# A change to a kernel

A Trainium2 kernel in raw Bass. Each change is traced through the code before it is run; then its result is given, and at the end why.

## The inputs

From the reference program:

~~~python
kernel_name = 'mk_flamingo_gated_d2_seqx_r4_3807a4'
~~~

The reference program's inputs, by name, type and shape:

~~~text
x: float32 [16, 256, 256]
ctx_1024: float32 [16, 256, 256]
g_xattn: float32 [2]
g_ffn: float32 [2]
L0_xattn_Wq: float32 [256, 256]
L0_xattn_bq: float32 [256]
L0_xattn_Wk: float32 [256, 256]
L0_xattn_bk: float32 [256]
L0_xattn_Wv: float32 [256, 256]
L0_xattn_bv: float32 [256]
L0_xattn_Wo: float32 [256, 256]
L0_xattn_bo: float32 [256]
L0_ffn_gate_w: float32 [8, 256]
L0_ffn_w1: float32 [8, 256, 896]
L0_ffn_w2: float32 [8, 896, 256]
L0_ffn_w3: float32 [8, 256, 896]
L1_xattn_Wq: float32 [256, 256]
L1_xattn_bq: float32 [256]
L1_xattn_Wk: float32 [256, 256]
L1_xattn_bk: float32 [256]
L1_xattn_Wv: float32 [256, 256]
L1_xattn_bv: float32 [256]
L1_xattn_Wo: float32 [256, 256]
L1_xattn_bo: float32 [256]
L1_ffn_router_weight: float32 [16, 256]
L1_ffn_e_bias: float32 [16]
L1_ffn_gate_w: float32 [16, 128, 256]
L1_ffn_up_w: float32 [16, 128, 256]
L1_ffn_down_w: float32 [16, 256, 128]
L1_ffn_sh_gate_w: float32 [256, 256]
L1_ffn_sh_up_w: float32 [256, 256]
L1_ffn_sh_down_w: float32 [256, 256]
~~~

## The kernel

This version passes the check below. Parts that the changes do not touch are left out, as marked.

~~~python
import math
from contextlib import ExitStack
import numpy as np
import concourse.bass as bass
from concourse import mybir
F32 = mybir.dt.float32
F16 = mybir.dt.float16
U32 = mybir.dt.uint32
ACT = mybir.ActivationFunctionType
ALU = mybir.AluOpType
AX = mybir.AxisListType
P = 128
D = 256
KT = D // P
B, S = 16, 256
TT = S // P
NT = B * TT
# ... lines 18 to 20 left out
H, DH = 16, 16
SLOT = 32
GH = P // SLOT
G = H // GH
EPS = 1e-5
def flamingo_kernel(nc, a, out):
# ... lines 27 to 30 left out
    def hold(eng, counter, value):
        eng.wait_ge(counter, value)
# ... lines 33 to 44 left out
    psum = nc.alloc_psum_tensor("ps", [P, 8, 512], F32)
# ... lines 46 to 78 left out
    def layernorm_scale(tag):
        ve = sem(f"{tag}_var_eps")
        sq = sem(f"{tag}_sqrt")
        ch = sem(f"{tag}_rstd_chain")
        with nc.Block() as block:
            @block.vector
            def _(dve):
# ... lines 86 to 95 left out
                ):
                    step().then_inc(ch, 1)
                    n += 1
                    dve.wait_ge(ch, n)
# ... lines 100 to 103 left out
    PER = dict(xn=1, tx=1, tc=1, kp=1, qp=1, vp=1, k1t=1, q1t=1, k2t=1, q2t=2, sc=8, mx=8, av=4, ot=2, ont=1, y=1,
               xh=1, ch=1, kh=1, qh=1, vv=1, k1=1, q1=1, k2=1, ex=8, take=2, oh=1,
               xl=1, cl=1, kl=1, ql=1, q2=2, max=8, rd=2, on=2, ol=1, xnew=1, st=2, agg=2,
               krot=1, qrot=1, kf=1, qf=1, kdup=1, qdup=1, mask=8)
    rope_only = ("krot", "qrot", "kf", "qf")
    asem = {k: sem("a_" + k) for k in PER}
    ctx_in = [sem("a_ctx_in0"), sem("a_ctx_in1")]
    def attention(L):
# ... lines 112 to 114 left out
        causal_band = L == 1
        SPAN = 3 * P if causal_band else 2 * S
        xin = sb("ctx_in", [P, 2, TT, D], F32)
        xn = sb("xn", [P, 2, TT, D], F32)
        xT = sb("xT", [P, 2, KT, S], F16)
        cT = sb("cT", [P, 2, KT, S], F16)
        wk = sb("wk", [P, 2, KT, D], F16)
        wq = sb("wq", [P, 2, KT, D], F16)
        wv = sb("wv", [P, 2, KT, D], F16)
        wo = sb("wo", [P, 2, KT, D], F16)
        bk = sb("bk", [P, D], F16)
        bq = sb("bq", [P, D], F16)
        bo = sb("bo", [P, D], F16)
        ones = sb("ones", [P, P], F16)
        kT1 = sb("kT1", [P, TT, H, SLOT], F16)
        kT2 = sb("kT2", [P, TT, H, SLOT], F16)
        qT1 = sb("qT1", [P, TT, H, SLOT], F16)
        qT2 = sb("qT2", [P, 2, TT, H, SLOT], F16)
# ... lines 133 to 141 left out
        oT = sb("oT", [P, 2, KT, S], F16)
        stt = sb("row_stats", [P, TT, 6], F32)
        if causal_band:
            kf = sb("k_rotated", [P, TT, D], F32)
            kr = sb("k_swapped", [P, TT, D], F32)
            qf = sb("q_rotated", [P, TT, D], F32)
# ... lines 148 to 186 left out
        with nc.Block() as block:
            @block.sync
            def _(sp):
                for i, k in enumerate(("wk", "wq", "wv", "wo")):
                    width = 2 * D if i < 2 else D
                    sp.dma_start(wld[:, i, :, 0:width], a[f"L{L}_{k}"].rearrange("p k n -> p k n")).then_inc(wl[i], 16)
                for i, k in enumerate(("bk", "bq")):
                    sp.dma_start(bcol[:, i, :], a[f"L{L}_{k}"]).then_inc(bl, 16)
                for p0 in (0, SLOT):
                    sp.dma_start(brow[p0:p0 + 1, :], a[f"L{L}_bo"]).then_inc(bl, 16)
                sp.dma_start(bvc[:, :], a[f"L{L}_bv"]).then_inc(bl, 16)
# ... lines 198 to 204 left out
            def _(pool):
# ... lines 206 to 208 left out
                pool.memset(ones[:, :], 1.0).then_inc(b_set, 1)
# ... lines 210 to 252 left out
            def _(act):
                A = nc.scalar.activation
                act.wait_ge(bl, 16 * 5)
                A(brep[:, :, :, :], bcol[:, :, :].unsqueeze(3).broadcast_to([P, 2, G, P]), ACT.Copy).then_inc(b_rep, 1)
                for i in range(4):
# ... lines 258 to 261 left out
                    src = heads16[i] if i < 2 else plain[i - 2]
# ... lines 263 to 267 left out
                    else:
                        A(dst, src, ACT.Copy).then_inc(w_hi, 1)
                act.wait_ge(b_set, 1)
                act.wait_ge(b_T, 1)
                for i, t in enumerate((bk, bq)):
                    A(by_head(bhi[:, i, :]), bias_rows[i], ACT.Copy)
                    A(by_head(t[0:1, :]), bias_rows[i][0:1], ACT.Copy)
                act.wait_ge(bo_sum, 1)
                A(bo[0:1, :], brow[0:1, :], ACT.Copy)
                A(bhi[SLOT:SLOT + 1, 2, :], brow[SLOT:SLOT + 1, :], ACT.Copy).then_inc(b_hi, 1)
                if causal_band:
                    act.wait_ge(r_T, 1)
                    for i, t in enumerate((cos, sin)):
                        A(t[:, :, :], psum[:, 1, i * 2 * P:(i + 1) * 2 * P].rearrange("p (t n) -> p t n", t=TT)[:, :, 0:DH],
                          ACT.Copy)
            @block.vector
            def _(dve):
                V = nc.vector
                dve.wait_ge(wl[3], 16)
                V.tensor_scalar(wld[:, 3, :, 0:D], wld[:, 3, :, 0:D], gate[:, 2 * L:2 * L + 1], None, ALU.mult)\
                 .then_inc(w_sc, 1)
                for i in range(4):
                    dve.wait_ge(w_hi, i + 1)
                    src = heads16[i] if i < 2 else plain[i - 2]
                    if i < 2:
                        for c in range(KT):
                            V.tensor_tensor(split[i][:, 1, c], src[:, c], split[i][:, 0, c], ALU.subtract)
                    else:
                        V.tensor_tensor(split[i][:, 1], src, split[i][:, 0], ALU.subtract)
                dve.wait_ge(bl, 16 * 5)
                dve.wait_ge(bo_mm, 1)
                for p0 in (0, SLOT):
                    row = brow[p0:p0 + 1, :]
                    last = V.scalar_tensor_tensor(row, row, gate[p0:p0 + 1, 2 * L:2 * L + 1],
# ... lines 302 to 304 left out
                for i, t in enumerate((bk, bq)):
                    V.tensor_tensor(by_head(t[SLOT:SLOT + 1, :]), bias_rows[i][SLOT:SLOT + 1],
                                    by_head(bhi[SLOT:SLOT + 1, i, :]), ALU.subtract)
                V.tensor_tensor(bo[SLOT:SLOT + 1, :], brow[SLOT:SLOT + 1, :], bhi[SLOT:SLOT + 1, 2, :], ALU.subtract)
        pro.close()
        waited_for = {}
        def need(eng, name, m, k=0):
            if 0 <= m < B:
                value = (m if name in rope_only else B * L + m) * PER[name] + k + 1
                if waited_for.get((eng, name), 0) < value:
                    waited_for[eng, name] = value
                    eng.wait_ge(asem[name], value)
        def need_latest(eng, *events):
            for name, m, k in events:
                if 0 <= m < B:
                    need(eng, name, m, k)
                    return
# ... lines 322 to 326 left out
        with nc.Block() as block:
            @block.sync
            def _(sp):
                for m in range(B):
                    need(sp, "tc", m - 2)
                    sp.dma_start(xin[:, m % 2, :, :], ctx_dram[m, :, :, :]).then_inc(ctx_in[m % 2], 16)
            @block.tensor
            def _(pe):
                mm = nc.tensor.matmul
                def input_transposes(m, bank, src, counter):
                    for c in range(KT):
                        for t in range(TT):
# ... lines 339 to 355 stand in the diff
                            last = nc.tensor.transpose(
                                half16[bank - 4][:, i * S + t * P:i * S + (t + 1) * P],
                                src[:, t, g * GH:(g + 1) * GH, :].rearrange("p h r -> p (h r)"), ident16[:, :])
                    last.then_inc(asem[counter], 1)
                def scores_and_maxima(i, s):
                    scoring, maxing = 0 <= i < B, 0 <= i + 1 < B
                    g, jp = step(s)
                    ja = [2 * jp, 2 * jp + 1]
                    jb = [2 * (1 - jp), 2 * (1 - jp) + 1]
                    u, w_ = i % 3, (i + 1) % 3
                    if scoring:
                        need(pe, "k1", i)
                        need(pe, "q1", i)
                        need(pe, "k2", i)
                        need(pe, "q2", i, g // 2)
                        need_latest(pe, ("ex", i, s - 1) if s else ("ex", i - 1, 7))
                    if maxing:
                        need(pe, "k1", i + 1)
                        need(pe, "q1", i + 1)
                        need_latest(pe, ("max", i + 1, s - 1) if s else ("max", i, 7))
                        if causal_band:
                            for b_ in range(2):
                                mm(MX[:, b_, 0:SPAN], ident16[:, :], masks[:, :], start=True, stop=False)
                    def score(kt, second):
                        q0 = kt * P if causal_band else 0
                        c0 = kt * S
                        for b_, j in enumerate(ja):
                            r = slice(j * SLOT, (j + 1) * SLOT)
                            lhs, rhs = (K2[:, u], Q2[:, :, :]) if second else (K1[:, u], Q1[:, u])
                            last = mm(SC[:, b_, c0:c0 + S - q0], lhs[r, g, kt * P:(kt + 1) * P], rhs[r, g, q0:S],
                                      start=not second, stop=second, tile_position=(j * SLOT, 0))
                        if kt == TT - 1 and second:
                            last.then_inc(asem["sc"], 1)
                    def maximum(t):
                        k1_ = (t + 1) * P if causal_band else S
                        c0 = t * P if causal_band else t * S
                        for b_, j in enumerate(jb):
                            r = slice(j * SLOT, (j + 1) * SLOT)
                            last = mm(MX[:, b_, c0:c0 + k1_], Q1[r, w_, g, t * P:(t + 1) * P], K1[r, w_, g, 0:k1_],
                                      start=not causal_band, stop=t == TT - 1 or not causal_band, tile_position=(j * SLOT, 0))
                        if t == TT - 1:
                            last.then_inc(asem["mx"], 1)
# ... lines 398 to 404 left out
                def values(i, g):
                    need(pe, "mask", i, 2 * g + 1)
                    need(pe, "vv", i)
                    need_latest(pe, ("take", i, g // 2 - 1) if g >= 2 else ("take", i - 1, 1))
                    for kt in range(TT):
                        q0 = kt * P if causal_band else 0
                        for j in range(GH):
                            last = mm(psum[j * SLOT:(j + 1) * SLOT, 6, (g % 2) * S + q0:(g % 2 + 1) * S],
                                      v[:, i % 4, kt, g * GH + j, :], pr[:, g % 2, j, kt * S:(kt + 1) * S - q0],
                                      start=kt == 0, stop=kt == TT - 1, tile_position=(0, j * SLOT))
                    last.then_inc(asem["av"], 1)
                def tokens_of_o(m, t):
                    need(pe, "take", m, 1)
                    if t:
                        need(pe, "on", m, 0)
                    else:
                        need(pe, "xnew", m - 1)
                    for g in range(G):
                        last = nc.tensor.transpose(psum[:, 7, g * P:(g + 1) * P], o[:, g, t * P:(t + 1) * P],
                                                   ident32[:, :])
                    last.then_inc(asem["ot"], 1)
                def columns_of_o(m):
                    need(pe, "on", m, 1)
                    for c in range(KT):
                        for t in range(TT):
# ... lines 430 to 465 stand in the diff
                                need(pe, "k1", i + 2)
# ... lines 467 to 472 stand in the diff
                                need_latest(pe, ("cl", i + 3, 0), ("q2", i, 1), ("vv", i + 2, 0))
                                slot_transposes(5, kT2, range(G), "k2t")
                            if x3:
# ... lines 476 to 512 stand in the diff
                def exp(i, s):
                    g, jp = step(s)
                    need(act, "sc", i, s)
                    need_latest(act, ("av", i, g - 2) if g >= 2 else ("av", i - 1, g + 2))
                    A(pr[:, g % 2, 2 * jp:2 * jp + 2, :], SC[:, :, 0:SPAN], ACT.Exp,
                      scale=1.0 / math.sqrt(DH)).then_inc(asem["ex"], 1)
                def upper(dst, bank, counter):
                    A(dst, psum[:, bank, :].rearrange("p (c s) -> p c s", c=KT), ACT.Copy).then_inc(asem[counter], 1)
                def heads_of(t):
                    return t.rearrange("p t (h d) -> p (t h) d", d=DH)
                def slots_of(t):
                    return t.rearrange("p t h r -> p (t h) r")
                def take(m, k):
                    need(act, "av", m, 2 * k + 1)
                    need(act, "ot", m - 1, 1)
# ... lines 528 to 546 stand in the diff
                             .then_inc(asem["k1"], 1)
                        if s == 2:
                            if x3:
                                need(act, "tc", i + 3)
                                need(act, "vp", i + 2)
                                upper(cT[:, 0], 5, "ch")
                            if x2:
                                need(act, "q1t", i + 2)
                                A(Q1[:, (i + 2) % 3], half16[0].rearrange("p (g s) -> p g s", g=G), ACT.Copy)\
                                 .then_inc(asem["q1"], 1)
                        if s == 3 and x2:
                            need(act, "k2t", i + 2)
                            A(K2[:, (i + 2) % 3], half16[1].rearrange("p (g s) -> p g s", g=G), ACT.Copy)\
                             .then_inc(asem["k2"], 1)
                        if s == 4:
                            if x3 and not causal_band:
# ... lines 563 to 571 stand in the diff
                                A(slots_of(kT1)[:, :, 0:DH], heads_of(kf), ACT.Copy).then_inc(asem["kh"], 1)
                            if x3 and not causal_band:
                                need(act, "qp", i + 3)
# ... lines 575 to 594 stand in the diff
                    need(pool, "tx", m - 2)
                    for t in range(TT):
                        nt = m * TT + t
                        last = pool.tensor_scalar(xn[:, m % 2, t, :], x[:, nt, :], rstd[:, nt:nt + 1],
                                                  nmr[:, nt:nt + 1], ALU.mult, ALU.add)
                    last.then_inc(asem["xn"], 1)
                def mask(i, s):
                    g, jp = step(s)
                    need(pool, "ex", i, s)
                    blocks = pr[:, g % 2, 2 * jp:2 * jp + 2, :].rearrange("p j (b n) -> p j b n", n=P)
                    if causal_band:
# ... lines 606 to 609 left out
                        nc.gpsimd.affine_select(one, one, [[0, 2], [-1, P]], ALU.is_ge, 0.0, base=0,
                                                channel_multiplier=1).then_inc(asem["mask"], 1)
                    else:
                        two = blocks[:, :, 0:4:3, :]
                        pool.tensor_tensor(two, two, half[:, :].unsqueeze(1).unsqueeze(1).broadcast_to([P, 2, 2, P]),
                                           ALU.mult).then_inc(asem["mask"], 1)
                kslots = [t.rearrange("p t h r -> p (t h) r") for t in (kT1, kT2)]
                def copies_of_k(m):
                    need(pool, "kh", m)
                    need(pool, "k1t", m - 1)
                    pool.tensor_copy(kslots[0][:, :, DH:SLOT], kslots[0][:, :, 0:DH]).then_inc(asem["kdup"], 1)
                    if causal_band:
                        need(pool, "k2t", m - 1)
                        pool.tensor_tensor(kslots[1][:, :, 0:DH], kf[:, :, :].rearrange("p t (h d) -> p (t h) d", d=DH),
                                           kslots[0][:, :, 0:DH], ALU.subtract).then_inc(asem["kl"], 1)
                def copies_of_q(m):
                    need(pool, "qh", m)
                    need(pool, "q2t", m - 2, 1)
                    first = qT1[:, :, :, :].rearrange("p t h r -> p (t h) r")
                    second = qT2[:, m % 2].rearrange("p t h r -> p (t h) r")
                    pool.tensor_copy(second[:, :, 0:DH], first[:, :, 0:DH]).then_inc(asem["qdup"], 1)
                    if causal_band:
                        pool.tensor_tensor(first[:, :, DH:SLOT], qf[:, :, :].rearrange("p t (h d) -> p (t h) d", d=DH),
                                           first[:, :, 0:DH], ALU.subtract).then_inc(asem["ql"], 1)
# ... lines 634 to 641 stand in the diff
                        x3 = 0 <= i + 3 < B
# ... lines 643 to 655 stand in the diff
                def maximum(m, s):
                    g, jp = step(s)
                    need(dve, "mx", m, s)
                    h0 = g * GH + 2 * (1 - jp)
                    if causal_band:
                        for t in range(TT):
                            last = V.tensor_reduce(qT2[:, m % 2, t, h0:h0 + 2, DH], MX[:, :, t * P:(2 * t + 1) * P],
                                                   AX.X, ALU.max, negate=True)
                    else:
                        last = V.tensor_reduce(qT2[:, m % 2, :, h0:h0 + 2, DH].rearrange("p t h -> p h t"),
                                               MX.rearrange("p h (t k) -> p h t k", t=TT), AX.X, ALU.max, negate=True)
                    last.then_inc(asem["max"], 1)
                def lower(dst, bank, hi, counter):
                    V.tensor_tensor(dst, psum[:, bank, :].rearrange("p (c s) -> p c s", c=KT), hi, ALU.subtract)\
                     .then_inc(asem[counter], 1)
                def rotate(m, bank, f_, r_, proj, counter):
                    need(dve, proj, m)
                    by_head = psum[:, bank, :].rearrange("p (t h d) -> p t h d", t=TT, d=DH)
# ... lines 674 to 680 left out
                    V.tensor_tensor(r4[:, :, :, h8:DH], by_head[:, :, :, 0:h8], table(sin, h8, DH), ALU.mult)\
                     .then_inc(asem[counter], 1)
                def reciprocals(m, t):
                    need(dve, "ot", m, t)
                    heads = psum[:, 7, :].rearrange("p (h r) -> p h r", r=SLOT)
                    V.reciprocal(rd[:, t, :], heads[:, :, DH]).then_inc(asem["rd"], 1)
                def normalise(m, t):
                    heads = psum[:, 7, :].rearrange("p (h r) -> p h r", r=SLOT)
                    need(dve, "rd", m, t)
                    V.tensor_tensor(on[:, t, :].rearrange("p (h d) -> p h d", h=H), heads[:, :, 0:DH],
                                    rd[:, t, :].unsqueeze(2).broadcast_to([P, H, DH]), ALU.mult)\
                     .then_inc(asem["on"], 1)
                def take_q2(m, k, bank):
                    need(dve, "q2t", m, k)
                    need(dve, "sc", m - 1, 4 * k + 3)
                    V.tensor_copy(Q2[:, 2 * k:2 * k + 2, :], half16[bank - 4][:, 0:2 * S]
                                  .rearrange("p (g s) -> p g s", g=2)).then_inc(asem["q2"], 1)
# ... lines 698 to 737 stand in the diff
                                need(dve, "kh", i + 3)
                                need(dve, "k2t", i + 2)
# ... lines 740 to 756 stand in the diff
                            V.tensor_tensor(both, psum[:, 7, :].rearrange("p (t d) -> p t d", t=TT), both, ALU.add)\
                             .then_inc(asem["xnew"], 1)
        stack.close()
    def moe0():
        E0, F0 = 8, 896
        FT = F0 // P
        ROWS = B * CAP
        CH = 256
        NC = ROWS // CH
        CT = CH // P
        STEPS = E0 * NC
# ... lines 768 to 779 left out
        xn = rb("xn", [P, NT, D], F32)
        xT = rb("xT32", [P, KT, RT * P], F32)
# ... lines 782 to 792 left out
        oh = rb("one_hot", [P, 2, RT, E0], F32)
# ... lines 794 to 813 left out
        ch = sem("m0_chain")
# ... lines 815 to 825 left out
        with nc.Block() as block:
# ... lines 827 to 864 left out
            def _(act):
                def take(n):
                    act.wait_ge(xT_done, n + 1)
                    if n:
                        act.wait_ge(lg_done, n)
                    nc.scalar.activation(xT[:, :, :], psum[:, 0:4, :].rearrange("p b s -> p (b s)")
                                         .rearrange("p (c s) -> p c s", c=KT), ACT.Copy).then_inc(xT_out, 1)
# ... lines 872 to 888 left out
            def _(dve):
                V = nc.vector
                def normalise(n):
                    for t in range(RT):
                        nt = n * RT + t
                        last = V.tensor_scalar(xn[:, nt, :], x[:, nt, :], mv[:, nt, 0:1], rstd[:, nt:nt + 1],
                                               ALU.subtract, ALU.mult)
                    last.then_inc(xn_ready, 1)
                steps = 0
                def link(ins):
                    nonlocal steps
                    steps += 1
                    ins.then_inc(ch, 1)
                    dve.wait_ge(ch, steps)
                normalise(0)
                for n in range(RG):
# ... lines 905 to 928 left out
                    V.tensor_tensor(msk[:, :, :], oh[:, 0, :, :], oh[:, 1, :, :], ALU.add).then_inc(m_ready, 1)
# ... lines 930 to 961 left out
        xT = fb("xT", [P, 2, 2, KT, ROWS], F16)
# ... lines 963 to 983 left out
        with nc.Block() as block:
            @block.sync
            def _(sp):
                for counter, number in ((w_loaded, 48), (w_hi, 3), (w_lo, 3), (rows_in, 16), (rT_done, 1),
                                        (xT_hi, 1), (xT_lo, 1), (h_done, FT), (s_done, FT), (g_done, FT), (hh, FT),
                                        (hl, FT), (y_done, 1), (y_out, 1), (y_free, 1)):
                    sp.sem_inc(counter, number)
        def both_(eng, prepare, compute, e, u, c, n):
            compute(u, c, n, lambda: prepare(e + 1, 1 - u, c, n + NC))
        with nc.Block() as block:
# ... lines 994 to 1014 left out
            def _(pe):
                mm = nc.tensor.matmul
# ... lines 1017 to 1076 left out
            def _(act):
                A = nc.scalar.activation
                def prepare(e, u, c, q):
                    act.wait_ge(rT_done, q + 2)
                    A(xT[:, u, 0, :, bass.ds(c * CH, CH)], psum[:, 3, :].rearrange("p (c s) -> p c s", c=KT),
                      ACT.Copy).then_inc(xT_hi, 1)
                def weights(e, u):
                    for m in range(3):
                        act.wait_ge(w_loaded, (e + 2) * 48)
                        A(wh[:, u, 0, m, :], wl[:, m, :], ACT.Copy).then_inc(w_hi, 1)
                def compute(u, c, n, fill):
                    for f_ in range(FT):
                        act.wait_ge(h_done, (n + 1) * FT + f_ + 1)
                        act.wait_ge(g_done, (n + 1) * FT + f_ - 1)
                        A(hsb[:, f_ % 2, :], psum[:, f_ % 3, 0:CH], ACT.Silu).then_inc(s_done, 1)
                        upper(n, f_)
                    fill()
                def upper(n, f_):
                    act.wait_ge(g_done, (n + 1) * FT + f_ + 1)
                    if f_ == 0:
                        act.wait_ge(y_done, n + 1)
                    A(hT[:, 0, f_, :], hp[:, f_ % 2, :], ACT.Copy).then_inc(hh, 1)
# ... lines 1099 to 1114 left out
            def _(dve):
                V = nc.vector
                def prepare(e, u, c, q):
                    dve.wait_ge(xT_hi, q + 2)
                    V.tensor_tensor(xT[:, u, 1, :, bass.ds(c * CH, CH)],
                                    psum[:, 3, :].rearrange("p (c s) -> p c s", c=KT),
                                    xT[:, u, 0, :, bass.ds(c * CH, CH)], ALU.subtract).then_inc(xT_lo, 1)
# ... lines 1122 to 1126 left out
                def lower(n, f_):
                    dve.wait_ge(hh, (n + 1) * FT + f_ + 1)
                    V.tensor_tensor(hT[:, 1, f_, :], hp[:, f_ % 2, :], hT[:, 0, f_, :], ALU.subtract).then_inc(hl, 1)
# ... lines 1130 to 1162 left out
        with nc.Block() as block:
            @block.sync
            def _(sp):
                for counter, number in ((gi_ready, 1), (used, NB * 2 * TT), (st_chain, 5)):
                    sp.sem_inc(counter, number)
# ... lines 1168 to 1197 left out
    def moe1():
# ... lines 1199 to 1217 left out
        xn = rb("xn", [P, 2, RT, D], F32)
        xT = rb("xT32", [P, KT, RT * P], F32)
# ... lines 1220 to 1236 left out
        oh = rb("one_hot", [P, RT, K1, E1], F32)
# ... lines 1238 to 1251 left out
        ch = sem("m1_chain")
# ... lines 1253 to 1263 left out
        with nc.Block() as block:
# ... lines 1265 to 1296 left out
            def _(act):
                A = nc.scalar.activation
                n_ = NE // NL
                for c in range(NL):
                    act.wait_ge(w_loaded, 16 * (c + 1))
                    A(wh[:, 0, c * n_:(c + 1) * n_, :], wl[:, :, :], ACT.Copy).then_inc(w_hi, 1)
                for n in range(RG):
# ... lines 1304 to 1306 left out
                    A(xT[:, :, :], transposed, ACT.Copy).then_inc(xT_out, 1)
                    A(xTa[:, 0, :, n * RT * P:(n + 1) * RT * P], transposed, ACT.Copy).then_inc(xT_hi, 1)
# ... lines 1309 to 1314 left out
            def _(dve):
# ... lines 1316 to 1322 left out
                def link(ins):
                    nonlocal steps
                    steps += 1
                    ins.then_inc(ch, 1)
                    dve.wait_ge(ch, steps)
                def normalise(n):
                    if n > 1:
                        dve.wait_ge(xT_done, n - 1)
                    for t in range(RT):
                        nt = n * RT + t
                        last = V.tensor_scalar(xn[:, n % 2, t, :], x[:, nt, :], mv[:, nt, 0:1], rstd[:, nt:nt + 1],
                                               ALU.subtract, ALU.mult)
                    last.then_inc(xn_ready, 1)
# ... lines 1336 to 1402 left out
        with nc.Block() as block:
            @block.sync
            def _(sp):
                for counter, number in ((h_done, 3), (s_done, 3), (g_done, 3), (hh, 3), (hl, 3), (y_done, 3),
                                        (y_add, 3 * CT)):
                    sp.sem_inc(counter, number)
# ... lines 1409 to 1419 left out
        with nc.Block() as block:
            @block.tensor
            def _(pe):
                mm = nc.tensor.matmul
                def wt(half, e, m):
# ... lines 1425 to 1448 left out
            def _(act):
                A = nc.scalar.activation
                def head(c, e, u, n):
                    act.wait_ge(h_done, n + 4)
                    act.wait_ge(g_done, n + 1)
                    A(hsb[:, u, :], psum[:, 2 * u, :], ACT.Silu).then_inc(s_done, 1)
                    act.wait_ge(g_done, n + 4)
                    act.wait_ge(y_done, n + 1)
                    A(hT[:, u, 0, :], hp[:, u, :], ACT.Copy).then_inc(hh, 1)
# ... lines 1458 to 1499 left out
def _constants():
# ... lines 1501 to 1514 left out
    k2 = np.zeros((2, GH, SLOT, GH, G, S), np.float16)
# ... lines 1516 to 1522 left out
    for L in range(2):
# ... lines 1524 to 1542 left out
    for L in range(2):
# ... lines 1544 to 1576 left out
~~~

## The check

Each version is built for the chip and then run in the instruction-level simulator with its race detector on. The run must end, and the outputs must be finite and agree with the reference within bounds. A version can fail by a data race, a semaphore race, a deadlock, NaN or inf, wrong values, a read of memory that it has not written, or a refusal by the build. The simulator fills memory that was never written with NaN and refuses most reads of bytes that still belong to an earlier tile.

## Change 1, to the kernel above

~~~diff
--- before.py
+++ after.py
@@ -339,17 +339,17 @@
                             last = nc.tensor.transpose(psum[:, bank, c * S + t * P:c * S + (t + 1) * P],
                                                        src[:, m % 2, t, c * P:(c + 1) * P], ident32[:, :])
                     last.then_inc(asem[counter], 1)
-                def project(bank, src, wt, bias, counter):
-                    for t in range(TT):
-                        k = 0
-                        for c in range(KT):
-                            for xs_, ws_ in ((0, 0), (0, 1), (1, 0)):
-                                last = mm(psum[:, bank, t * D:(t + 1) * D], src[:, xs_, c, t * P:(t + 1) * P],
-                                          wt[:, ws_, c, :], start=k == 0, stop=bias is None and k == 5)
-                                k += 1
-                        if bias is not None:
-                            last = mm(psum[:, bank, t * D:(t + 1) * D], ones[:, :], bias[:, :], start=False, stop=True)
-                    last.then_inc(asem[counter], 1)
+                def project(t, bank, src, wt, bias, counter):
+                    k = 0
+                    for c in range(KT):
+                        for xs_, ws_ in ((0, 0), (0, 1), (1, 0)):
+                            last = mm(psum[:, bank, t * D:(t + 1) * D], src[:, xs_, c, t * P:(t + 1) * P],
+                                      wt[:, ws_, c, :], start=k == 0, stop=bias is None and k == 5)
+                            k += 1
+                    if bias is not None:
+                        last = mm(psum[:, bank, t * D:(t + 1) * D], ones[:, :], bias[:, :], start=False, stop=True)
+                    if t == TT - 1:
+                        last.then_inc(asem[counter], 1)
                 def slot_transposes(bank, src, groups, counter):
                     for i, g in enumerate(groups):
                         for t in range(TT):
@@ -430,36 +430,32 @@
                             last = nc.tensor.transpose(psum[:, 7, c * S + t * P:c * S + (t + 1) * P],
                                                        on[:, t, c * P:(c + 1) * P], ident32[:, :])
                     last.then_inc(asem["ont"], 1)
-                for i in range(-3, B + 1):
+                for i in range(-4, B + 1):
                     for s in range(8):
                         scores_and_maxima(i, s)
-                        x3, x2, x0 = 0 <= i + 3 < B, 0 <= i + 2 < B, 0 <= i < B
-                        o1 = 0 <= i - 1 < B
+                        x4, x3, x2 = 0 <= i + 4 < B, 0 <= i + 3 < B, 0 <= i + 2 < B
+                        x1, x0, o1 = 0 <= i + 1 < B, 0 <= i < B, 0 <= i - 1 < B
                         if s == 0:
-                            if x3:
-                                need(pe, "xn", i + 3)
-                                need(pe, "q2", i, 0)
-                                input_transposes(i + 3, 4, xn, "tx")
+                            if x0:
+                                need(pe, "max", i, 7)
+                                need(pe, "qdup", i)
+                                need_latest(pe, ("vv", i + 2, 0), ("k2", i + 1, 0), ("q2", i - 1, 1))
+                                slot_transposes(5, qT2[:, i % 2], (2, 3), "q2t")
                             if o1:
                                 values(i - 1, 3)
                         if s == 1:
-                            if x0:
-                                need(pe, "max", i, 7)
-                                need(pe, "qdup", i)
-                                need_latest(pe, ("vv", i + 2, 0), ("q2", i - 1, 1))
-                                slot_transposes(5, qT2[:, i % 2], (2, 3), "q2t")
+                            if o1:
+                                tokens_of_o(i - 1, 0)
+                            if x3:
+                                pe.wait_ge(ctx_in[(i + 3) % 2], 16 * (B // 2 * L + (i + 3) // 2 + 1))
+                                need_latest(pe, ("q2", i, 1), ("vv", i + 2, 0))
+                                input_transposes(i + 3, 5, xin, "tc")
                             if x2:
                                 need(pe, "kh", i + 2)
                                 need(pe, "kdup", i + 2)
                                 need_latest(pe, ("xl", i + 3, 0), ("q2", i, 0))
                                 slot_transposes(4, kT1, range(G), "k1t")
-                            if o1:
-                                tokens_of_o(i - 1, 0)
                         if s == 2:
-                            if x3:
-                                pe.wait_ge(ctx_in[(i + 3) % 2], 16 * (B // 2 * L + (i + 3) // 2 + 1))
-                                need_latest(pe, ("q2", i, 1), ("vv", i + 2, 0))
-                                input_transposes(i + 3, 5, xin, "tc")
                             if x2:
                                 need(pe, "qh", i + 2)
                                 need(pe, "ql", i + 2)
@@ -467,6 +463,8 @@
                                 slot_transposes(4, qT1, range(G), "q1t")
                             if x0:
                                 values(i, 0)
+                            if o1:
+                                tokens_of_o(i - 1, 1)
                         if s == 3:
                             if x2:
                                 need(pe, "kl", i + 2)
@@ -476,37 +474,47 @@
                                 need(pe, "ch", i + 3)
                                 need(pe, "cl", i + 3)
                                 need_latest(pe, ("q1", i + 2, 0), ("xl", i + 3, 0))
-                                project(4, cT, wk, bk, "kp")
+                                for t in range(TT):
+                                    project(t, 4, cT, wk, bk, "kp")
+                        if s == 4:
                             if o1:
-                                tokens_of_o(i - 1, 1)
-                        if s == 4:
+                                columns_of_o(i - 1)
+                            if x0:
+                                values(i, 1)
                             if x3:
                                 need(pe, "xh", i + 3)
                                 need(pe, "xl", i + 3)
                                 need_latest(pe, ("k2", i + 2, 0), ("cl", i + 3, 0))
-                                project(5, xT, wq, bq, "qp")
-                            if x0:
-                                values(i, 1)
-                            if o1:
-                                columns_of_o(i - 1)
+                                project(0, 5, xT, wq, bq, "qp")
                         if s == 5:
-                            if 0 <= i + 1 < B:
+                            if x3:
+                                project(1, 5, xT, wq, bq, "qp")
+                            if x1:
                                 need(pe, "max", i + 1, 3)
                                 need(pe, "qdup", i + 1)
-                                need(pe, "krot" if causal_band else "kl", i + 3)
-                                need(pe, "q1", i + 2)
-                                need(pe, "q2", i, 0)
+                                need_latest(pe, ("krot" if causal_band else "kl", i + 3, 0), ("q1", i + 2, 0), ("q2", i, 0))
                                 slot_transposes(4, qT2[:, (i + 1) % 2], (0, 1), "q2t")
-                        if s == 6:
-                            if x3:
-                                need(pe, "qrot" if causal_band else "ql", i + 3)
-                                project(5, cT, wv, None, "vp")
-                            if x0:
-                                values(i, 2)
                             if o1:
                                 need(pe, "oh", i - 1)
                                 need(pe, "ol", i - 1)
-                                project(7, oT, wo, bo, "y")
+                                project(0, 7, oT, wo, bo, "y")
+                        if s == 6:
+                            if x0:
+                                values(i, 2)
+                            if x3:
+                                need(pe, "qrot" if causal_band else "ql", i + 3)
+                                project(0, 5, cT, wv, None, "vp")
+                        if s == 7:
+                            if o1:
+                                project(1, 7, oT, wo, bo, "y")
+                            if x3:
+                                project(1, 5, cT, wv, None, "vp")
+                            if x4:
+                                need(pe, "xn", i + 4)
+                                need(pe, "q2", i + 1, 0)
+                                need(pe, "q1", i + 2)
+                                need(pe, "krot" if causal_band else "kl", i + 3)
+                                input_transposes(i + 4, 4, xn, "tx")
             @block.scalar
             def _(act):
                 A = nc.scalar.activation
@@ -528,19 +536,14 @@
                     A(o[:, 2 * k:2 * k + 2, :], psum[:, 6, :].rearrange("p (g s) -> p g s", g=2), ACT.Copy)\
                      .then_inc(asem["take"], 1)
                 bank_of = {b_: psum[:, b_, :].rearrange("p (a d) -> p a d", d=DH) for b_ in (4, 5)}
-                for i in range(-3, B + 1):
+                for i in range(-4, B + 1):
                     for s in range(8):
                         if 0 <= i < B:
                             exp(i, s)
-                        x3, x2, x0 = 0 <= i + 3 < B, 0 <= i + 2 < B, 0 <= i < B
-                        o1 = 0 <= i - 1 < B
-                        if s == 0:
-                            if x3:
-                                need(act, "tx", i + 3)
-                                need(act, "qp", i + 2)
-                                upper(xT[:, 0], 4, "xh")
-                            if o1:
-                                take(i - 1, 1)
+                        x4, x3, x2 = 0 <= i + 4 < B, 0 <= i + 3 < B, 0 <= i + 2 < B
+                        x0, o1 = 0 <= i < B, 0 <= i - 1 < B
+                        if s == 0 and o1:
+                            take(i - 1, 1)
                         if s == 1 and x2:
                             need(act, "k1t", i + 2)
                             A(K1[:, (i + 2) % 3], half16[0].rearrange("p (g s) -> p g s", g=G), ACT.Copy)\
@@ -563,9 +566,13 @@
                                 need(act, "kp", i + 3)
                                 need(act, "k1t", i + 2)
                                 A(slots_of(kT1)[:, :, 0:DH], bank_of[4], ACT.Copy).then_inc(asem["kh"], 1)
+                            if o1:
+                                need(act, "ont", i - 1)
+                                need(act, "y", i - 2)
+                                upper(oT[:, 0], 7, "oh")
+                        if s == 5:
                             if x0:
                                 take(i, 0)
-                        if s == 5:
                             if x3 and causal_band:
                                 need(act, "kf", i + 3)
                                 need(act, "k1t", i + 2)
@@ -575,20 +582,21 @@
                                 need(act, "q1t", i + 2)
                                 need(act, "qdup", i + 2)
                                 A(slots_of(qT1)[:, :, 0:DH], bank_of[5], ACT.Copy).then_inc(asem["qh"], 1)
-                            if o1:
-                                need(act, "ont", i - 1)
-                                need(act, "y", i - 2)
-                                upper(oT[:, 0], 7, "oh")
-                        if s == 7 and x3:
-                            if causal_band:
-                                need(act, "qf", i + 3)
-                                need(act, "q1t", i + 2)
-                                need(act, "qdup", i + 2)
-                                A(slots_of(qT1)[:, :, 0:DH], heads_of(qf), ACT.Copy).then_inc(asem["qh"], 1)
-                            need(act, "vp", i + 3)
-                            need(act, "av", i - 1, 3)
-                            A(v[:, (i + 3) % 4].rearrange("p t h r -> p (t h) r")[:, :, 0:DH], bank_of[5], ACT.Copy)\
-                             .then_inc(asem["vv"], 1)
+                        if s == 6 and x3 and causal_band:
+                            need(act, "qf", i + 3)
+                            need(act, "q1t", i + 2)
+                            need(act, "qdup", i + 2)
+                            A(slots_of(qT1)[:, :, 0:DH], heads_of(qf), ACT.Copy).then_inc(asem["qh"], 1)
+                        if s == 7:
+                            if x3:
+                                need(act, "vp", i + 3)
+                                need(act, "av", i - 1, 3)
+                                A(v[:, (i + 3) % 4].rearrange("p t h r -> p (t h) r")[:, :, 0:DH], bank_of[5],
+                                  ACT.Copy).then_inc(asem["vv"], 1)
+                            if x4:
+                                need(act, "tx", i + 4)
+                                need(act, "qp", i + 3)
+                                upper(xT[:, 0], 4, "xh")
             @block.gpsimd
             def _(pool):
                 def norm(m):
@@ -634,8 +642,7 @@
                 def sums(m, f_, r_, rot, ready):
                     need(pool, rot, m)
                     pool.tensor_tensor(f_[:, :, :], f_[:, :, :], r_[:, :, :], ALU.add).then_inc(asem[ready], 1)
-                norm(0)
-                for i in range(-3, B + 1):
+                for i in range(-4, B + 1):
                     for s in range(8):
                         if 0 <= i < B:
                             mask(i, s)
@@ -643,13 +650,14 @@
                         if s == 4 and x3 and causal_band:
                             sums(i + 3, kf, kr, "krot", "kf")
                         if s == 5 and x3:
-                            copies_of_k(i + 3)
                             if causal_band:
                                 sums(i + 3, qf, qr, "qrot", "qf")
-                        if s == 6 and 0 <= i + 4 < B:
-                            norm(i + 4)
-                        if s == 7 and x3:
-                            copies_of_q(i + 3)
+                            copies_of_k(i + 3)
+                        if s == 6:
+                            if 0 <= i + 4 < B:
+                                norm(i + 4)
+                            if x3:
+                                copies_of_q(i + 3)
             @block.vector
             def _(dve):
                 V = nc.vector
@@ -698,40 +706,39 @@
                 bank_of = {b_: psum[:, b_, :].rearrange("p (a d) -> p a d", d=DH) for b_ in (4, 5)}
                 slots = {k: t[:, :, :, :].rearrange("p t h r -> p (t h) r")
                          for k, t in (("k1", kT1), ("k2", kT2), ("q1", qT1))}
-                for i in range(-3, B + 2):
+                for i in range(-4, B + 2):
                     for s in range(8):
-                        x3, x2, x0 = 0 <= i + 3 < B, 0 <= i + 2 < B, 0 <= i < B
-                        o1 = 0 <= i - 1 < B
+                        x3, x1, x0 = 0 <= i + 3 < B, 0 <= i + 1 < B, 0 <= i < B
+                        o1, o2 = 0 <= i - 1 < B, 0 <= i - 2 < B
                         if s == 2 and o1:
-                            reciprocals(i - 1, 0)
-                        if s == 4 and o1:
+                            normalise(i - 1, 0)
+                        if s == 3 and o1:
                             reciprocals(i - 1, 1)
-                        if 0 <= i + 1 < B:
+                        if x1:
                             maximum(i + 1, s)
-                        if s == 0:
-                            if x3:
-                                need(dve, "xh", i + 3)
-                                lower(xT[:, 1], 4, xT[:, 0], "xl")
-                            if 0 <= i - 2 < B:
+                        if s == 0 and x3:
+                            need(dve, "xh", i + 3)
+                            lower(xT[:, 1], 4, xT[:, 0], "xl")
+                        if s == 1:
+                            if x0:
+                                take_q2(i, 1, 5)
+                            if o2:
                                 need(dve, "xnew", i - 2)
                                 for t in range(TT):
                                     V.bn_stats(stt[:, t, :], x[:, (i - 2) * TT + t, :]).then_inc(asem["st"], 1)
-                        if s == 1:
-                            if x0:
-                                take_q2(i, 1, 5)
-                            if 0 <= i - 2 < B:
+                            if o1:
+                                reciprocals(i - 1, 0)
+                        if s == 2 and x3:
+                            need(dve, "ch", i + 3)
+                            lower(cT[:, 1], 5, cT[:, 0], "cl")
+                        if s == 3:
+                            if o1:
+                                normalise(i - 1, 1)
+                            if o2:
                                 for t in range(TT):
                                     need(dve, "st", i - 2, t)
                                     V.bn_aggr(mv[:, (i - 2) * TT + t, :], stt[:, t, :]).then_inc(asem["agg"], 1)
-                        if s == 2:
-                            if o1:
-                                normalise(i - 1, 0)
-                            if x3:
-                                need(dve, "ch", i + 3)
-                                lower(cT[:, 1], 5, cT[:, 0], "cl")
                         if s == 4:
-                            if o1:
-                                normalise(i - 1, 1)
                             if x3 and causal_band:
                                 rotate(i + 3, 4, kf, kr, "kp", "krot")
                             if x3 and not causal_band:
@@ -740,17 +747,17 @@
                                 V.tensor_tensor(slots["k2"][:, :, 0:DH], bank_of[4], slots["k1"][:, :, 0:DH],
                                                 ALU.subtract).then_inc(asem["kl"], 1)
                         if s == 5:
+                            if o1:
+                                need(dve, "oh", i - 1)
+                                lower(oT[:, 1], 7, oT[:, 0], "ol")
                             if x3 and causal_band:
                                 rotate(i + 3, 5, qf, qr, "qp", "qrot")
                             if x3 and not causal_band:
                                 need(dve, "qh", i + 3)
                                 V.tensor_tensor(slots["q1"][:, :, DH:SLOT], bank_of[5], slots["q1"][:, :, 0:DH],
                                                 ALU.subtract).then_inc(asem["ql"], 1)
-                            if 0 <= i + 1 < B:
-                                take_q2(i + 1, 0, 4)
-                        if s == 6 and o1:
-                            need(dve, "oh", i - 1)
-                            lower(oT[:, 1], 7, oT[:, 0], "ol")
+                        if s == 6 and x1:
+                            take_q2(i + 1, 0, 4)
                         if s == 7 and o1:
                             need(dve, "y", i - 1)
                             both = x[:, (i - 1) * TT:i * TT, :]
~~~

### Trace

1. Hunks in order.
 - `project` takes `t`, and only `t == TT - 1` increments.
 - PE schedule: starts at -4; `tx` moves to s7 for item i+4 (bank 4); second `q2t` to s0 (bank 5); `tc` to s1; `tokens_of_o(.,1)` to s2; `y`, `qp`, `vp` split over two steps (banks 7, 5, 5); three `need`s become one `need_latest`.
 - Activation: `xh` to s7 for i+4, `oh` to s4, `take(i,0)` to s5, causal `qh` to s6.
 - Pool: `norm(0)` goes into the loop, q sums go before `copies_of_k`, `copies_of_q` moves to s6.
 - Vector: normalise/reciprocals earlier, `bn_stats` to s1, `bn_aggr` to s3, `ol` to s5, `take_q2(i+1,0)` to s6.

2. Split `project`. Does another matmul with `start` hit the same bank between the halves and clear written bits? qp: t=0 at s4 and t=1 opening s5, only scores and maxima between. vp: s6 and s7, with `y` (bank 7) and scores between. y: s5 and s7, with `values` (bank 6) and vp (bank 5) between. Each half's group is finished by its own stop before the other begins, and the two halves use disjoint columns. A start clears bits, not data, per the Trainium skill's page on PSUM, so the finished half keeps its sums. Readers wait for the one increment after t=1; matmuls complete in program order, so it covers both halves.

3. Bank 4 in a middle trip, i=5: tx(8) at trip 4 s7, k1t(7) s1, q1t(7) s2, kp(8) s3, q2t(6,0) s5, tx(9) s7. Is each reader waited for? k1t: `("xl", i + 3, 0)`; xl itself follows xh on the same bytes. q1t: `need(pe, "k1", i + 2)`. kp: q1(7). q2t: krot(8), or kl(8), which follows kh(8). tx(9): q2(6,0).
 Edges: i=-4, tx(0) has no predecessor. i=-3, tx(1) waits krot(0)/kl(0), the reader of kp(0). i=-2, tx(2) waits krot(1). i=-1, tx(3) waits q2(0,0). At i=13, x3 is false, so k1t(15) waits q2(13,0), and q2t(14,0) falls back to q1(15). At i=14 the fallback is q2(14,0). Each matches the bank's last reader.

4. Bank 5: q2t(i,1) s0, tc s1, k2t s3, qp s4/5, vp s6/7. q2t at i=5 waits vv(7), read after vp(7). At i=14, vv(16) is out of range and k2(15) is chosen; trip 13 ended bank 5 with k2t(15). At i=15, q2(14,1) is chosen; trip 14 only had q2t(14,1). tc(8) waits q2(5,1); tc(1) at i=-2 waits vv(0). k2t waits cl, qp waits k2 (or cl for item 0), and vp waits qrot/ql, the later of the q readers. All covered.

5. Bank 7 and o, at trip i for item i-1. `tokens_of_o(.,0)` waits xnew(i-2), the last reader of y. `tokens_of_o(.,1)` waits on(.,0). Its producer order on Vector is reciprocals at s1, normalise opening s2, both before `maximum(i+1, 2)`, whereas PE issues mx(.,2) at the top of s2; nothing circles. Reciprocals(.,1) at s3 needs ot from PE s2, which is before PE s3. `columns_of_o` at s4 waits on(.,1) from Vector s3. oh at Activation s4 waits ont and y(i-2); ol follows at s5; `project(0, 7` waits both. The overwrite of `o` by `take(i, 0)` waits ot(i-1,1).

6. The Pool queue is the sharp question. `copies_of_q(i+3)` has `need(pool, "q2t", m - 2, 1)`, that is q2t(i+1,1), which PE issues only in trip i+1 s0. It now stands in Pool s6, ahead of `mask(i, 7)`. Does PE need mask(i,7) before that transpose? PE s6 `values(i, 2)` needs mask(i,5), done at Pool s5. PE s7: scores need ex(i,6); y and vp(1) wait for nothing new; tx(i+4) needs xn(i+4), and `norm(i + 4)` precedes `copies_of_q` in s6. Trip i+1 s0: scores need ex(i,7), where exp waits sc and av(i,1), not a mask. Then q2t(i+1,1) needs max(i+1,7), qdup(i+1) and vv(i+3). vv comes from Activation s7, needing vp(i+3) and av(i-1,3), both earlier. Only after it does `values(i-1, 3)` (for the new trip) need mask(.,7). The hunk places `slot_transposes(5, qT2[:, i % 2], (2, 3), "q2t")` ahead of `values(i - 1, 3)`, so the cycle is broken by that order. First trips: item -2 is skipped.

7. Rest of Pool. s5 `sums(qf)` before `copies_of_k`: qrot comes from Vector s5, after ol, which needs oh from Activation s4 and so ont from PE s4. qp's second half tops PE s5. `copies_of_k` needs kh from Activation s5, after `take(i, 0)` needing av(i,1) (PE s4, mask(i,3)). No edge returns to Pool's blocked place. Causal qh at Activation s6 needs qf from Pool s5 and qdup(i+2), released by q2t(i,1) at PE s0. Closed.

8. Does the q2t at PE s5 wait for something late? max(i+1,3) and krot/kl are from Vector s3 and s4; krot needs kp from PE s3. Then y needs ol, from Vector s5 after `maximum(i+1, 5)`, whose mx PE issued at the top of s5. `take_q2(i+1,0)` at Vector s6 feeds tx at PE s7; its own waits are q2t(.,0) and sc(i,3). xnew at Vector s7 needs y, which PE s7 finishes before vp and tx. No circle.

9. Single buffers. `xT`: xh(i+4) at Activation s7 waits qp(i+3), and xl follows xh. `cT`: ch waits vp(i+2), from PE's previous s7. `xn[:, m % 2]`: norm waits tx(m-2). `xin`: the DMA waits tc(m-2). `oT`: oh waits y(i-2), ol follows oh. `qf`/`qr` reuse: rotation of item m needs qp(m), issued after q1t(m-1), which needed ql(m-1). `kf` likewise: kp(m) follows k2t(m-1), which needed kl(m-1). Lines 674 to 680 are left out, but these chains order the reuse without them.

10. Vector RAW: normalise waits rd, bn_aggr waits st, bn_stats waits xnew. stt reuse has bn_aggr earlier on Vector than the xnew increment that bn_stats waits for. At i=B+1=17, o2 covers item 15, while o1 is false; range(-4, B+2) reaches it. PE and Activation end at 16, where o1 covers item 15. Counts per layer remain PER*B.

11. Names: PE defines x4, x3, x2, x1, x0, o1; Activation x4, x3, x2, x0, o1; Vector x3, x1, x0, o1, o2. The used conditions match, and no operand shape or memory changes.

12. Weighing: no unordered pair and no cycle was found. The riskiest new placement is `copies_of_q` ahead of `mask(i, 7)`, closed by q2t preceding `values(i - 1, 3)` in PE s0; the riskiest bank access is tx in s7, closed by `need(pe, "q2", i + 1, 0)` and the startup `krot`/`kl` wait. The remaining doubt lies in omitted lines. The forecast is a pass.

Verdict before the run: it passes the check (chance of passing: 88 in 100).

### Result

The version passed the check. It also gave the right result on a Trainium2 chip.

## Why change 1 passed

A near version deadlocked:

~~~text
DeadlockException: Deadlock detected!
simulate(): machine quiescent with 33 timeline(s) still parked — deadlock:
  core 0 I-286: parked on SemWait { wait: SyncWait { sync_type: semaphore, id: 106, ant_name: Some("a_tc"), wait_mode: sem_ge_imm, wait_value: Some(4), wait_reg: None }, receive_overhead_ns: 0 }
  core 0 I-4821: parked on SemWait { wait: SyncWait { sync_type: semaphore, id: 114, ant_name: Some("a_sc"), wait_mode: sem_ge_imm, wait_value: Some(2), wait_reg: None }, receive_overhead_ns: 8 }
[cut]
~~~

From that version to this one:

~~~diff
--- before.py
+++ after.py
@@ -440,5 +440,5 @@
                                 need(pe, "max", i, 7)
                                 need(pe, "qdup", i)
-                                need_latest(pe, ("vv", i + 3, 0), ("k2", i + 2, 0), ("q2", i - 1, 1))
+                                need_latest(pe, ("vv", i + 2, 0), ("k2", i + 1, 0), ("q2", i - 1, 1))
                                 slot_transposes(5, qT2[:, i % 2], (2, 3), "q2t")
                             if o1:
~~~

The place most easily broken is the second-half query transpose, moved to the top of PE's trip. It overwrites bank 5, last used by `vp`, so it must wait for the reader of that use. The passing line `need_latest(pe, ("vv", i + 2, 0), ("k2", i + 1, 0), ("q2", i - 1, 1))` names item i+2: its `vp` was issued in trip i-1, steps 6 and 7, and Activation's copy in trip i-1, step 7, needs nothing after this transpose.

The near version waits for `("vv", i + 3, 0)`. `need_latest` takes the first item in range, so at i=0 PE waits for vv(3). vv(3) needs vp(3), which the same PE queue issues only in steps 6 and 7 of that trip, behind the wait. PE waits on its own later work.

The message fits. `a_sc` at 2 is `exp(0, 1)` waiting for the second scores; only sc(0,0) precedes the blocked wait. `a_tc` at 4 is the sync queue waiting for tc(3), issued in trip 0 step 1. The printed part does not show PE's own parked wait, so that link is read from the code.

The rule comes from the code: a wait must name an event whose producers do not stand behind it in the same queue.

The trace in hindsight. Steps 4 and 6 decided it. Step 4 checked the range selection at items 5, 14 and 15; step 6 placed q2t(i+1,1) after vv(i+3), whose vp and `av` are earlier, and before `values(i - 1, 3)`. The near version breaks the first part of that order: its wait names vv(i+4), whose vp is later in the PE queue; q2t still stands before `values(i - 1, 3)` there.

Recounted: tx(8) in trip 4, q2(13,0) for k1t(15), mask(i,5) for `values(i, 2)`, av(i,1) for `take(i, 0)`, and i=17 reaching item 15 all agree with the code.

Step 6's av(i,1) for `exp(i, 7)` rests on `step(s)`, whose body is not printed. The doubt over omitted lines in step 12 is settled by the pass in the simulator and the right result on the chip.

To carry over. When a transpose or matmul that reuses a PSUM bank moves to an earlier step of an unrolled pipeline, recompute the item index in its wait: name the bank's last use already issued, and follow that event's producers to see that none is queued behind the wait.
